# A change to a kernel

A Trainium2 kernel in raw Bass. Each change is traced through the code before it is run; then its result is given, and at the end why.

## The inputs

From the reference program:

~~~python
kernel_name = 'mk_metaformer_d1_conv_nhwc256_r4_10b186'
~~~

The reference program's inputs, by name, type and shape:

~~~text
x: float32 [32, 16, 16, 64]
L0_conv_w_q: float32 [1, 1, 64, 256]
L0_conv_w_k: float32 [1, 1, 64, 256]
L0_conv_w_v: float32 [1, 1, 64, 256]
L0_conv_w_local: float32 [3, 3, 256, 256]
L0_conv_b_local: float32 [256]
L0_conv_w_out: float32 [1, 1, 256, 64]
L0_conv_b_out: float32 [64]
L0_ffn_Wg: float32 [64, 8]
L0_ffn_bg: float32 [8]
L0_ffn_W1: float32 [8, 64, 256]
L0_ffn_b1: float32 [8, 256]
L0_ffn_W2: float32 [8, 256, 64]
L0_ffn_b2: float32 [8, 64]
~~~

## The kernel

This version passes the check below. Parts that the changes do not touch are left out, as marked.

~~~python
import numpy as np
import concourse.bass as bass
from concourse import mybir
from contextlib import ExitStack
F32 = mybir.dt.float32
F16 = mybir.dt.float16
U32 = mybir.dt.uint32
ACT = mybir.ActivationFunctionType
ALU = mybir.AluOpType
AX = mybir.AxisListType
B, HI, WI, C = 32, 16, 16, 64
HEADS, DK, WSZ = 8, 32, 8
HC = HEADS * DK
E, HID = 8, 256
P = 128
WT = WSZ * WSZ
NT = B * HI * WI // P
TG = 4
NG = NT // TG
GT = TG * P
IG = GT // (HI * WI)
PAIRS = HEADS // 2
EP = E // 2
TAPS = 9
PADW = WI + 2
CH = E * HID // P
EPS_C, EPS_T = 1e-6, 1e-5
SCALE = DK ** -0.5
XS = 16.0
WS = 16.0
def at(g, per, extra):
    i, off = g
    static = off * per + extra
    return static if i is None else i * (2 * per) + static
def sh(g, d):
    return (g[0], g[1] + d)
def real(g):
    return g[0] is not None or 0 <= g[1] < NG
def is_step(g, s):
    return g[0] is None and g[1] == s
def tile(g, u):
    return sh(g, u // TG), u % TG
def idx(g, per, extra=0):
    return at(g, per, extra)
def wait(eng, sem, value):
    if isinstance(value, int) and value <= 0:
        return
    eng.wait_ge(sem, value)
def steps(eng, body, first, last):
    for s in range(first, 4):
        body((None, s))
    with eng.Fori(2, NG // 2 - 1) as i:
        body((i, 0))
        body((i, 1))
    for s in range(NG - 2, last + 1):
        body((None, s))
def expert(c):
    return 2 * (c // 4) + c % 2, (c % 4) // 2
N2 = NT - 4 * TG
GATE = 21
def program(nc, x, w_q, w_k, w_v, w_local, b_local, w_out, b_out, wg, bg, w1, b1, w2, b2, out):
    ctx = ExitStack()
    with ctx:
        def sb(name, shape, dt=F32):
            return ctx.enter_context(nc.sbuf_tensor(name, shape, dt))
        def sem(name):
            return ctx.enter_context(nc.semaphore(name))
        ident = sb("ident", [P, P])
        ident16 = sb("ident16", [P, P], F16)
        iota8 = sb("iota8", [P, E])
        sel = sb("sel", [2 * E, EP, P], F16)
        wq_sb = sb("wq_sb", [C, HC])
        wk_sb = sb("wk_sb", [C, HC])
        wv_sb = sb("wv_sb", [C, HC])
        wqT = sb("wqT", [DK, HEADS, 2, C])
        wkT = sb("wkT", [DK, HEADS, C])
        wvTh = sb("wvTh", [DK, HEADS, C])
        wvT = sb("wvT", [P, 2, 2, C])
        wloc = sb("wloc", [P, 2, TAPS, HC])
        wo_sb = sb("wo_sb", [P, 2, C])
        wo_h = sb("wo_h", [DK, HEADS, C])
        vlT = sb("vlT", [P, TAPS, 2, P])
        rows = sb("rows", [23, P])
        cols = sb("cols", [P, 23])
        ybias = sb("ybias", [P, 1])
        bg_sb = sb("bg_sb", [P, E])
        g32 = sb("g32", [P, HEADS * C])
        g_hi = sb("g_hi", [P, HEADS * C], F16)
        g_lo = sb("g_lo", [P, HEADS * C], F16)
        cv32 = sb("cv32", [P, TAPS * C])
        cv = sb("cv", [P, TAPS, 2, C], F16)
        wvo = sb("wvo", [P, PAIRS, C])
        w1_sb = sb("w1_sb", [P, E * HID])
        w1_hi = sb("w1_hi", [P, E * HID], F16)
        w1_lo = sb("w1_lo", [P, E * HID], F16)
        wg_sb = sb("wg_sb", [P, E])
        wg_hl = sb("wg_hl", [P, 2, E], F16)
        w2_sb = sb("w2_sb", [P, E, 2, C])
        x_sb = sb("x_sb", [P, NT, C])
        x1 = sb("x1", [P, NT, C])
        st = sb("st", [P, NT, 6])
        mean = sb("mean", [P, NT])
        rstd = sb("rstd", [P, NT])
        va = sb("va", [P, NT])
        vb = sb("vb", [P, NT])
# ... lines 106 to 138 left out
        acc = sb("acc", [P, 2, GT])
        ob = sb("ob", [P, 2, TG, C])
        banks = [ctx.enter_context(nc.psum_tensor(f"bank{i}", [P, 512], F32)) for i in range(8)]
        wts = sem("wts")
        wts2 = sem("wts2")
        wlocs = sem("wlocs")
        ffnw = sem("ffnw")
        xl = [sem(f"xl{i}") for i in range(4)]
        idn = sem("idn")
        prep_pe = sem("prep_pe")
        prep_cp = sem("prep_cp")
        vl_ready = sem("vl_ready")
        dself = sem("dself")
        pself = sem("pself")
        aself = sem("aself")
        w1_ready = sem("w1_ready")
        sq_in = sem("sq_in")
        sq_done = sem("sq_done")
# ... lines 157 to 182 left out
        half_ready = sem("half_ready")
# ... lines 184 to 203 left out
        x_tiles = x.rearrange("(t p) d -> p t d", p=P)
# ... lines 205 to 211 left out
        hidb = [banks[i] for i in range(4)]
        outb = [banks[4], banks[5]]
        ring = [banks[6], banks[7]]
        def half(bank):
            return bank[:, 0:256].bitcast(F16)
        @block.sync
        def _(sp):
            QT = NT // 4
            sp.dma_start(wq_sb[:], w_q[0, 0]).then_inc(wts, 16)
            sp.dma_start(wk_sb[:], w_k[0, 0]).then_inc(wts, 16)
            sp.dma_start(wv_sb[:], w_v[0, 0]).then_inc(wts, 16)
            for q in range(4):
                sp.dma_start(x_sb[:, q * QT:(q + 1) * QT, :], x_tiles[:, q * QT:(q + 1) * QT, :]).then_inc(xl[q], 16)
                if q == 0:
                    for k in range(2):
                        sp.dma_start(wloc[:, k], w_local.rearrange("a b i o -> i (a b) o")[k * P:(k + 1) * P]).then_inc(wlocs, 16)
            for h in range(2):
                sp.dma_start(w1_sb[h * C:(h + 1) * C, :].rearrange("c (e n) -> c e n", e=E),
                             w1.rearrange("e c n -> c e n")).then_inc(ffnw, 16)
            sp.dma_start(w2_sb[:], w2.rearrange("e (k n) c -> n e k c", n=P)).then_inc(ffnw, 16)
            def body(g):
                prv = sh(g, -1)
                if real(prv):
                    b = prv[1] % 2
                    wait(sp, out_ready, at(prv, 1, 1))
                    sp.dma_start(out_tiles[:, bass.ds(idx(prv, TG), TG), :], ob[:, b]).then_inc(stored[b], 16)
            steps(sp, body, 0, NG)
            for b in range(2):
                sp.wait_ge(stored[b], 16 * (NG // 2))
        @block.gpsimd
        def _(pool):
            nc.gpsimd.memset(ident[:], 0.0).then_inc(pself, 1)
            nc.gpsimd.iota(iota8[:], [[1, E]], base=0, channel_multiplier=0,
                           allow_small_or_imprecise_dtypes=True).then_inc(idn, 1)
            pool.wait_ge(pself, 1)
            nc.gpsimd.affine_select(out=ident[:], in_=ident[:], compare_op=ALU.not_equal, fill=1.0, base=0,
                                    pattern=[[-1, P]], channel_multiplier=1).then_inc(idn, 1)
            pool.wait_ge(idn, 2)
            nc.gpsimd.tensor_copy(ident16[:], ident[:]).then_inc(idn, 1)
            nc.gpsimd.memset(xsp[:], 0.0).then_inc(zeroed, 1)
            nc.gpsimd.memset(bd[:], 0.0).then_inc(zeroed, 1)
            def body(g):
                if is_step(g, 2):
                    pool.wait_ge(w1_ready, 2)
                    nc.gpsimd.tensor_tensor(w1_lo[:], w1_sb[:], w1_hi[:], ALU.subtract).then_inc(w1_ready, 1)
                for u in range(TG):
                    t, v = tile(g, u)
                    if not real(t):
                        continue
                    wait(pool, rs_ready, at(t, TG, v + 1))
                    wait(pool, pt_done, at(t, TG, v - 1))
                    nc.gpsimd.tensor_tensor(pn[:, v % 2, :].rearrange("p (h j) -> p h j", h=HEADS), pe_[:, v % 2],
                                            rs[:, v % 2].unsqueeze(2).broadcast_to([P, HEADS, WT]),
                                            ALU.mult).then_inc(pn_ready, 1)
            steps(pool, body, 0, NG - 1)
            def experts(g):
                if not real(g):
                    return
                b = g[1] % 2
                wait(pool, f_done, at(g, 1, -1))
                wait(pool, yw_ready, at(g, EP, 2))
                nc.gpsimd.tensor_tensor(acc[:, b], yw[:, 0], yw[:, 1], ALU.add).then_inc(acc_ready, 1)
                for p in (2, 3):
                    wait(pool, yw_ready, at(g, EP, p + 1))
                    wait(pool, acc_ready, at(g, 3, p - 1))
                    nc.gpsimd.tensor_tensor(acc[:, b], acc[:, b], yw[:, p], ALU.add).then_inc(acc_ready, 1)
            steps(pool, experts, 0, NG - 1)
        @block.scalar
        def _(act):
            act.dma_start(wo_sb[:], w_out[0, 0].rearrange("(k i) o -> i k o", i=P)).then_inc(wts2, 16)
            act.dma_start(wo_h[:], w_out[0, 0].rearrange("(h d) o -> d h o", d=DK)).then_inc(wts2, 16)
            act.dma_start(rows[0:16, :], b1.rearrange("e (k n) -> (e k) n", n=P)).then_inc(wts2, 16)
            act.dma_start(rows[16:20, :], b2.rearrange("(p e) n -> p (e n)", e=2)).then_inc(wts2, 16)
            act.dma_start(rows[20:22, :], b_local.rearrange("(k n) -> k n", n=P)).then_inc(wts2, 16)
            act.dma_start(rows[22:23, 0:C], b_out.unsqueeze(0)).then_inc(wts2, 16)
            act.dma_start(rows[22:23, C:P], b_out.unsqueeze(0)).then_inc(wts2, 16)
            act.dma_start(bg_sb[:], bg.unsqueeze(0).broadcast_to([P, E])).then_inc(ffnw, 16)
            for h in range(2):
                act.dma_start(wg_sb[h * C:(h + 1) * C, :], wg).then_inc(ffnw, 16)
            act.wait_ge(prep_pe, 1)
            nc.scalar.copy(wkT[:], banks[1][0:DK, :].rearrange("p (h c) -> p h c", h=HEADS)).then_inc(prep_cp, 1)
            nc.scalar.copy(wvTh[:], banks[2][0:DK, :].rearrange("p (h c) -> p h c", h=HEADS)).then_inc(prep_cp, 1)
            act.wait_ge(sq_in, 1)
            nc.scalar.sqrt(vb[:, 0:NT // 4], va[:, 0:NT // 4]).then_inc(sq_done, 1)
            def body(g):
                nxt = sh(g, 1)
                if is_step(g, 0):
                    for k in range(TAPS):
                        act.wait_ge(prep_pe, 3 + k)
                        nc.scalar.copy(vlT[:, k], banks[2 + k % 2][:, 0:2 * P].rearrange("p (a b) -> p a b", a=2)).then_inc(vl_ready, 1)
                        if k == 4:
                            act.wait_ge(sq_in, 2)
                            nc.scalar.sqrt(vb[:, NT // 4:], va[:, NT // 4:]).then_inc(sq_done, 1)
                    act.wait_ge(prep_pe, 3 + TAPS)
                    nc.scalar.mul(cv32[:, 0:8 * C], banks[4][:], WS).then_inc(vl_ready, 1)
                    nc.scalar.mul(cv32[:, 8 * C:], banks[1][:, 0:C], WS).then_inc(vl_ready, 1)
                if is_step(g, 2):
                    act.wait_ge(ffnw, 16 * 6)
                    nc.scalar.mul(w1_sb[:], w1_sb[:], WS).then_inc(w1_ready, 1)
                    act.wait_ge(w1_ready, 1)
                    nc.scalar.copy(w1_hi[:], w1_sb[:]).then_inc(w1_ready, 1)
                if is_step(g, NG - 1):
                    act.wait_ge(sq_in, 3)
                    nc.scalar.sqrt(vb[:, 0:N2], va[:, 0:N2]).then_inc(sq_done, 1)
                for u in range(TG):
                    if real(nxt):
# ... lines 318 to 357 left out
            def experts(g):
                nxt = sh(g, 1)
                if is_step(g, 0):
                    act.wait_ge(sq_in, 4)
                    nc.scalar.sqrt(vb[:, N2:], va[:, N2:]).then_inc(sq_done, 1)
                for j in range(CH // 2):
                    if real(g):
                        for c in (2 * j, 2 * j + 1):
                            e, k = expert(c)
                            wait(act, h_done, at(g, CH, c + 1))
                            wait(act, ffn2_done, at(g, CH // 2, (c - 4) // 2 + 1))
                            nc.scalar.activation(hh[:, c % 4], hidb[c % 4][:], ACT.Gelu, scale=1.0 / (XS * WS),
                                                 bias=cols[:, 2 * e + k:2 * e + k + 1]).then_inc(gelu_ready, 1)
                    if j == 3 and real(nxt):
                        wait(act, gate_step, at(nxt, GATE, 7))
                        nc.scalar.activation(th[:, nxt[1] % 2], gap[:, nxt[1] % 2], ACT.Tanh, scale=0.5).then_inc(tanh_ready, 1)
                    if j == 5 and real(nxt):
                        wait(act, wt_done, at(nxt, 1, 1))
                        wait(act, wb_done, at(nxt, EP, -EP))
                        nc.scalar.copy(wdT[:, nxt[1] % 2], half(ring[1])[0:2 * E]).then_inc(wt_ready, 1)
                    if j in (6, 7) and real(nxt):
                        for p in (2 * (j - 6), 2 * (j - 6) + 1):
                            wait(act, wb_done, at(nxt, EP, p + 1))
                            wait(act, yw_ready, at(nxt, EP, -EP))
                            nc.scalar.copy(wb[:, nxt[1] % 2, p], ring[p % 2][:]).then_inc(wb_ready, 1)
            steps(act, experts, -1, NG - 1)
        @block.vector
        def _(dve):
            n = [0]
            def link(ins):
                n[0] += 1
                ins.then_inc(dself, 1)
                dve.wait_ge(dself, n[0])
            def rsqrt(eps, count, lo, hi):
                me, qe, mo, qo = (st[:, lo:hi, k] for k in (1, 2, 4, 5))
                m, r, a, b_, v = (t[:, lo:hi] for t in (mean, rstd, va, vb, vc))
                link(nc.vector.tensor_tensor(m, me, mo, ALU.add))
                link(nc.vector.tensor_tensor(a, me, mo, ALU.subtract))
                link(nc.vector.tensor_tensor(b_, qe, qo, ALU.add))
                link(nc.vector.tensor_scalar(m, m, 0.5, None, ALU.mult))
                link(nc.vector.tensor_tensor(a, a, a, ALU.mult))
                link(nc.vector.tensor_scalar(b_, b_, 1.0 / C, eps, ALU.mult, ALU.add))
                link(nc.vector.scalar_tensor_tensor(v, a, 0.25, b_, ALU.mult, ALU.add))
                nc.vector.tensor_copy(a, v).then_inc(sq_in, 1)
                dve.wait_ge(sq_done, count)
                link(nc.vector.reciprocal(r, b_))
                link(nc.vector.tensor_tensor(b_, r, r, ALU.mult))
                link(nc.vector.tensor_tensor(a, b_, v, ALU.mult))
                link(nc.vector.tensor_scalar(a, a, -0.5 * XS, 1.5 * XS, ALU.mult, ALU.add))
                link(nc.vector.tensor_tensor(r, r, a, ALU.mult))
            def statistics(q):
                dve.wait_ge(xl[q], 16)
                with dve.Fori(0, NT // 16) as i:
                    for v in range(4):
                        nc.vector.bn_stats(st[:, q * 16 + i * 4 + v, :], x_sb[:, q * 16 + i * 4 + v, :]).then_inc(half_ready, 1)
            dve.wait_ge(prep_pe, 1)
            nc.vector.tensor_copy(wqT[:], banks[0][0:DK, :].rearrange("p (h c) -> p h c", h=HEADS)
                                  .unsqueeze(2).broadcast_to([DK, HEADS, 2, C])).then_inc(prep_cp, 1)
            nc.vector.tensor_copy(wvT[:], banks[3][:, 0:2 * C].rearrange("p (k c) -> p k c", k=2)
                                  .unsqueeze(2).broadcast_to([P, 2, 2, C])).then_inc(prep_cp, 1)
            nc.vector.tensor_copy(cols[:], banks[3][:, 256:256 + 23]).then_inc(prep_cp, 1)
            dve.wait_ge(idn, 3)
            link(nc.vector.tensor_tensor(
                sel[:].rearrange("k p (e c) -> k (p e) c", e=2),
                ident[0:2 * E, 0:E].unsqueeze(2).broadcast_to([2 * E, E, C]),
                ident[0:2 * E, E:2 * E].unsqueeze(2).broadcast_to([2 * E, E, C]), ALU.add))
            dve.wait_ge(prep_pe, 2)
            link(nc.vector.tensor_scalar(g32[:], banks[4][:], WS, None, ALU.mult))
            link(nc.vector.tensor_copy(g_hi[:], g32[:]))
            link(nc.vector.tensor_tensor(g_lo[:], g32[:], g_hi[:], ALU.subtract))
            link(nc.vector.tensor_scalar(wvo[:], banks[5][:, 0:PAIRS * C].rearrange("p (a c) -> p a c", a=PAIRS),
                                         WS, None, ALU.mult))
            link(nc.vector.memset(ybias[:], 0.0))
            nc.vector.tensor_tensor(ybias[0:C, :], banks[5][0:C, 256:257], cols[0:C, 22:23], ALU.add).then_inc(prep_cp, 1)
            statistics(0)
            dve.wait_ge(half_ready, NT // 4)
            rsqrt(EPS_C, 1, 0, NT // 4)
            def normalise(g, src, dup, hb):
                b = g[1] % 2
                for v in range(TG):
                    o = xn[:, b, v] if dup else xn[:, b, v, 0]
                    i = src[:, idx(g, TG, v), :]
                    if dup:
                        i = i.unsqueeze(1).broadcast_to([P, 2, C])
                    ins = nc.vector.tensor_scalar(o, i, mean[:, bass.ds(idx(g, TG, v), 1)],
                                                  rstd[:, bass.ds(idx(g, TG, v), 1)], ALU.subtract, ALU.mult)
                ins.then_inc(half_ready, 1)
                wait(dve, half_ready, at(g, 2, hb + 1))
                nc.vector.tensor_copy(hl[:, b, :, 0, :], xn[:, b, :, 0, :]).then_inc(half_ready, 1)
                wait(dve, half_ready, at(g, 2, hb + 2))
                nc.vector.tensor_tensor(hl[:, b, :, 1, :], xn[:, b, :, 0, :], hl[:, b, :, 0, :],
                                        ALU.subtract).then_inc(norm_ready, 1)
            def body(g):
                nxt, prv2, nn = sh(g, 1), sh(g, -2), sh(g, 2)
                if is_step(g, 0):
                    for q in range(1, 4):
                        statistics(q)
                    dve.wait_ge(half_ready, NT + 2 * 2)
                    rsqrt(EPS_C, 2, NT // 4, NT)
                    dve.wait_ge(vl_ready, TAPS + 2)
                    cvt = cv32[:].rearrange("p (t c) -> p t c", t=TAPS)
                    link(nc.vector.tensor_copy(cv[:, :, 0, :], cvt))
                    nc.vector.tensor_tensor(cv[:, :, 1, :], cvt, cv[:, :, 0, :], ALU.subtract).then_inc(prep_cp, 1)
                if is_step(g, 3):
                    dve.wait_ge(ffnw, 16 * 6)
                    link(nc.vector.tensor_scalar(wg_sb[:], wg_sb[:], WS, None, ALU.mult))
                    link(nc.vector.tensor_copy(wg_hl[:, 0], wg_sb[:]))
                    nc.vector.tensor_tensor(wg_hl[:, 1], wg_sb[:], wg_hl[:, 0], ALU.subtract).then_inc(prep_cp, 1)
                if is_step(g, NG - 1):
                    dve.wait_ge(st_ready, N2 // TG)
                    rsqrt(EPS_T, 3, 0, N2)
                for u in range(TG):
                    t, v = tile(g, u)
                    if real(t):
# ... lines 472 to 476 left out
                        nc.vector.tensor_tensor(sc[:, v % 2], src, mx[:, v % 2].unsqueeze(2).broadcast_to([P, HEADS, WT]),
                                                ALU.subtract).then_inc(sub_ready, 1)
                    t, v = tile(g, u - 1)
                    if real(t):
# ... lines 481 to 495 left out
                    if u == 2 and real(prv2):
# ... lines 497 to 500 left out
                        xd = x1[:, bass.ds(idx(prv2, TG), TG), :]
                        nc.vector.tensor_tensor(tmp[:, b], src[:, :, 0], xs, ALU.add).then_inc(x1_ready, 1)
                        wait(dve, x1_ready, at(prv2, 2, 1))
                        nc.vector.tensor_tensor(xd, src[:, :, 1], tmp[:, b], ALU.add).then_inc(x1_ready, 1)
                        wait(dve, x1_ready, at(prv2, 2, 2))
                        for v in range(TG):
# ... lines 507 to 511 left out
                            wait(dve, z_done, at(g, TG, -TG))
                            nc.vector.tensor_copy(bt[:, g[1] % 2, k * TG:(k + 1) * TG],
                                                  turn[BTA + k][:].rearrange("p (a b) -> p a b", a=TG)).then_inc(bt_ready, 1)
                    if u == 3:
                        if real(nn):
                            wait(dve, xt32_done, at(nn, 1, -1))
                            normalise(nn, x_sb, True, NT // 4 if g[0] is None and g[1] < 0 else NT)
            steps(dve, body, -2, NG + 1)
            def experts(g):
                nxt, nn, prv = sh(g, 1), sh(g, 2), sh(g, -1)
# ... lines 522 to 524 left out
                def pair_out(t, p):
                    wait(dve, ffn2_done, at(t, CH // 2, 2 * p + 2))
                    wait(dve, wb_ready, at(t, EP, p + 1))
                    wait(dve, acc_ready, at(t, 3, (-2, -2, -1, 0)[p]))
                    nc.vector.scalar_tensor_tensor(yw[:, p], outb[p % 2][:], cols[:, 16 + p:17 + p], wb[:, t[1] % 2, p],
                                                   ALU.add, ALU.mult).then_inc(yw_ready, 1)
                halves = ring[0][:].rearrange("p (t k c) -> p t k c", t=TG, k=2)
                def residual_high():
                    wait(dve, f_done, at(prv, 1, 1))
                    nc.vector.tensor_tensor(tmp[:, prv[1] % 2], halves[:, :, 0], x1[:, bass.ds(idx(prv, TG), TG), :],
                                            ALU.add).then_inc(o_step, 1)
# ... lines 536 to 538 left out
                    def step(ins):
                        done[0] += 1
                        ins.then_inc(gate_step, 1)
                    def after():
                        wait(dve, gate_step, at(nxt, GATE, done[0]))
# ... lines 544 to 579 left out
                for j in range(CH // 2):
# ... lines 581 to 589 left out
                    if j == 3:
# ... lines 591 to 594 left out
                        if real(prv):
                            b = prv[1] % 2
                            wait(dve, stored[b], at(sh(prv, -b), 8, 0))
                            wait(dve, o_step, at(prv, 1, 1))
                            nc.vector.tensor_tensor(ob[:, b], halves[:, :, 1], tmp[:, b], ALU.add).then_inc(out_ready, 1)
                    if j == 7 and real(nn):
                        wait(dve, xt2_done, at(nn, 1, -1))
                        normalise(nn, x1, False, NT + 2 * NG)
            steps(dve, experts, -2, NG)
        @block.tensor
        def _(pe):
            pe.wait_ge(wts, 48)
            pe.wait_ge(idn, 2)
            pe.wait_ge(wts2, 16 * 7)
            for bank, w in ((banks[0], wq_sb), (banks[1], wk_sb), (banks[2], wv_sb)):
                for h in range(HEADS):
                    nc.tensor.transpose(bank[0:DK, h * C:(h + 1) * C], w[:, h * DK:(h + 1) * DK], ident[0:C, 0:C])
            for k in range(2):
                nc.tensor.transpose(banks[3][:, k * C:(k + 1) * C], wv_sb[:, k * P:(k + 1) * P], ident[0:C, 0:C])
            nc.tensor.transpose(banks[3][:, 256:256 + 23], rows[:], ident[0:23, 0:23]).then_inc(prep_pe, 1)
            pe.wait_ge(prep_cp, 5)
            for h in range(HEADS):
                nc.tensor.matmul(banks[4][:, h * C:(h + 1) * C], wqT[:, h].rearrange("p a c -> p (a c)"), wkT[:, h],
                                 start=True, stop=True)
            for h in range(HEADS):
                o = (h % 2) * C
                nc.tensor.matmul(banks[5][o:o + C, (h // 2) * C:(h // 2 + 1) * C], wvTh[:, h], wo_h[:, h],
                                 start=True, stop=True)
            for k in range(2):
                last = nc.tensor.matmul(banks[5][0:C, 256:257], wo_sb[:, k], cols[:, 20 + k:21 + k], start=(k == 0), stop=(k == 1))
            last.then_inc(prep_pe, 1)
            pe.wait_ge(prep_cp, 6)
            def conv_weights():
                pe.wait_ge(wlocs, 32)
                for k in range(TAPS):
                    if k >= 2:
                        pe.wait_ge(vl_ready, k - 1)
                    for oc in range(2):
                        for ic in range(2):
                            last = nc.tensor.matmul(banks[2 + k % 2][:, oc * P:(oc + 1) * P], wloc[:, ic, k, oc * P:(oc + 1) * P],
                                                    wvT[:, ic].rearrange("p a c -> p (a c)"), start=(ic == 0), stop=(ic == 1))
                    last.then_inc(prep_pe, 1)
                pe.wait_ge(vl_ready, TAPS)
                for k in range(TAPS):
                    for oc in range(2):
                        last = nc.tensor.matmul(banks[4 if k < 8 else 1][:, (k % 8) * C:(k % 8 + 1) * C], vlT[:, k, oc], wo_sb[:, oc],
                                                start=(oc == 0), stop=(oc == 1))
                last.then_inc(prep_pe, 1)
                pe.wait_ge(vl_ready, TAPS + 2)
            def do_a(nxt, pr):
                b = nxt[1] % 2
                bank = turn[a_turn[pr]]
                rhs = xsp[:, b, :, 1:1 + HI, 1:1 + WI]
                for hv, wsp in enumerate((g_hi, g_lo)):
                    last = nc.tensor.matmul(bank[:], wsp[:, pr * P:(pr + 1) * P], rhs, start=(hv == 0), stop=(hv == 1))
                last.then_inc(a_done, 1)
            def body(g):
# ... lines 652 to 654 left out
                for u in range(TG):
# ... lines 656 to 670 left out
                    if u == 0 and real(g):
                        for k in range(2):
                            if k == 0 and real(sh(g, -3)):
                                wait(pe, x1_ready, at(sh(g, -3), 2, 2))
                            if k == 1:
                                wait(pe, a_ready, at(g, PAIRS, 3))
                            for a in range(TG):
                                last = nc.tensor.transpose(turn[BTA + k][:, a * P:(a + 1) * P],
                                                           bd[:, g[1] % 2, k * TG + a].rearrange("p a j -> p (a j)"), ident[:])
                            last.then_inc(bt_done, 1)
                    if u == 1:
                        if real(prv):
                            wait(pe, y_ready, at(prv, 1, 0))
                            if is_step(prv, 0):
                                pe.wait_ge(prep_cp, 7)
                            for k in range(TAPS):
                                rhs = xsp[:, prv[1] % 2, :, k // 3:k // 3 + HI, k % 3:k % 3 + WI]
                                last = nc.tensor.matmul(attb[:], cv[:, k].rearrange("p a c -> p (a c)"), rhs,
                                                        start=(k == 0), stop=False, skip_group_check=True)
                            last.then_inc(conv_done, 1)
                        if real(nxt):
                            wait(pe, norm_ready, at(nxt, 1, 1))
                            wait(pe, a_ready, at(nxt, PAIRS, 0))
                            for k in range(TG):
                                last = nc.tensor.transpose(half(turn[X16])[:, k * P:(k + 1) * P],
# ... lines 696 to 701 left out
                            last.then_inc(xt32_done, 1)
                    if u == 2:
                        if real(nxt):
                            wait(pe, xsp_ready, at(nxt, 1, 1))
                            wait(pe, bt_ready, at(nxt, 2, 0))
                            do_a(nxt, 0)
                            do_a(nxt, 1)
# ... lines 709 to 748 left out
                        last.then_inc(z_done, 1)
            steps(pe, body, -1, NG + 1)
            pe.wait_ge(w1_ready, 3)
            pe.wait_ge(prep_cp, 8)
            def experts(g):
                nxt, prv = sh(g, 1), sh(g, -1)
                def ffn2(t, j):
                    for c in (2 * j, 2 * j + 1):
                        e, k = expert(c)
                        hf = (e % 2) * C
                        wait(pe, gelu_ready, at(t, CH, c + 1))
                        if k == 0 and c % 2 == 0:
                            wait(pe, yw_ready, at(t, EP, c // 4 - 1))
                        last = nc.tensor.matmul(outb[(c // 4) % 2][hf:hf + C, :], w2_sb[:, e, k], hh[:, c % 4],
                                                start=(k == 0), stop=(k == 1))
                    last.then_inc(ffn2_done, 1)
# ... lines 765 to 816 left out
_INS = ['x', 'L0_conv_w_q', 'L0_conv_w_k', 'L0_conv_w_v', 'L0_conv_w_local', 'L0_conv_b_local', 'L0_conv_w_out',
        'L0_conv_b_out', 'L0_ffn_Wg', 'L0_ffn_bg', 'L0_ffn_W1', 'L0_ffn_b1', 'L0_ffn_W2', 'L0_ffn_b2']
def kernel(**inputs):
# ... lines 820 to 823 left out
    for name in _INS:
# ... lines 825 to 828 left out
        args.append(nc.dram_tensor(f"in_{name}", a.shape, mybir.dt.from_np(a.dtype), kind="ExternalInput").ap())
    args.append(nc.dram_tensor("out", (B * HI * WI, C), F32, kind="ExternalOutput").ap())
# ... lines 831 to 834 left out
~~~

## The check

Each version is built for the chip and then run in the instruction-level simulator with its race detector on. The run must end, and the outputs must be finite and agree with the reference within bounds. A version can fail by a data race, a semaphore race, a deadlock, NaN or inf, wrong values, a read of memory that it has not written, or a refusal by the build. The simulator fills memory that was never written with NaN and refuses most reads of bytes that still belong to an earlier tile. The race detector takes semaphore waits and drains, with what follows from them, as order. Queue order serves between TensorE's matmuls and transposes, except in the row-tile case below; on another engine it does not order a compute instruction's write after an earlier compute instruction's read, whatever the distance. It also counts as data races, when nothing orders them, two engines on one PSUM bank and 32-partition quadrant, reads included; two matmuls from different row tiles of one tiling mode into one bank and quadrant; and two Pool instructions in which different Q7 cores both read or both write the same 16 partitions, the cores being counted from each operand's start partition. A wait on an engine's compute instruction covers its earlier compute instructions. Most reads of SBUF or PSUM bytes last written under another tensor's name are refused, padding included.

## Change 1, to the kernel above

~~~diff
--- before.py
+++ after.py
@@ -57,6 +57,8 @@
 def expert(c):
     return 2 * (c // 4) + c % 2, (c % 4) // 2
 N2 = NT - 4 * TG
+TP = (TAPS + 1) // 2
+QT = NT // 4
 GATE = 21
 def program(nc, x, w_q, w_k, w_v, w_local, b_local, w_out, b_out, wg, bg, w1, b1, w2, b2, out):
     ctx = ExitStack()
@@ -75,11 +77,12 @@
         wqT = sb("wqT", [DK, HEADS, 2, C])
         wkT = sb("wkT", [DK, HEADS, C])
         wvTh = sb("wvTh", [DK, HEADS, C])
-        wvT = sb("wvT", [P, 2, 2, C])
+        wvT = sb("wvT", [P, 2, C])
         wloc = sb("wloc", [P, 2, TAPS, HC])
         wo_sb = sb("wo_sb", [P, 2, C])
         wo_h = sb("wo_h", [DK, HEADS, C])
-        vlT = sb("vlT", [P, TAPS, 2, P])
+        vl = sb("vl", [P, TP, HC])
+        vlT = sb("vlT", [P, TP, 2, P])
         rows = sb("rows", [23, P])
         cols = sb("cols", [P, 23])
         ybias = sb("ybias", [P, 1])
@@ -87,7 +90,7 @@
         g32 = sb("g32", [P, HEADS * C])
         g_hi = sb("g_hi", [P, HEADS * C], F16)
         g_lo = sb("g_lo", [P, HEADS * C], F16)
-        cv32 = sb("cv32", [P, TAPS * C])
+        cv32 = sb("cv32", [C, TAPS * C])
         cv = sb("cv", [P, TAPS, 2, C], F16)
         wvo = sb("wvo", [P, PAIRS, C])
         w1_sb = sb("w1_sb", [P, E * HID])
@@ -139,18 +142,34 @@
         acc = sb("acc", [P, 2, GT])
         ob = sb("ob", [P, 2, TG, C])
         banks = [ctx.enter_context(nc.psum_tensor(f"bank{i}", [P, 512], F32)) for i in range(8)]
-        wts = sem("wts")
-        wts2 = sem("wts2")
+        wqkv_in = sem("wqkv_in")
+        wout_in = sem("wout_in")
         wlocs = sem("wlocs")
+        rows_in = sem("rows_in")
         ffnw = sem("ffnw")
         xl = [sem(f"xl{i}") for i in range(4)]
         idn = sem("idn")
-        prep_pe = sem("prep_pe")
-        prep_cp = sem("prep_cp")
+        wT_done = sem("wT_done")
+        qk_ready = sem("qk_ready")
+        v_ready = sem("v_ready")
+        g_done = sem("g_done")
+        g_ready = sem("g_ready")
+        wvo_done = sem("wvo_done")
+        wvo_ready = sem("wvo_ready")
+        vl_done = sem("vl_done")
         vl_ready = sem("vl_ready")
+        cols_done = sem("cols_done")
+        cols_ready = sem("cols_ready")
+        vlT_done = sem("vlT_done")
+        vlT_ready = sem("vlT_ready")
+        cw_done = sem("cw_done")
+        cw_ready = sem("cw_ready")
+        ybias_ready = sem("ybias_ready")
+        cv_ready = sem("cv_ready")
+        cv_in = sem("cv_in")
+        gatew_ready = sem("gatew_ready")
         dself = sem("dself")
         pself = sem("pself")
-        aself = sem("aself")
         w1_ready = sem("w1_ready")
         sq_in = sem("sq_in")
         sq_done = sem("sq_done")
@@ -212,23 +231,33 @@
         hidb = [banks[i] for i in range(4)]
         outb = [banks[4], banks[5]]
         ring = [banks[6], banks[7]]
+        vltb = [banks[0], banks[2], banks[3]]
         def half(bank):
             return bank[:, 0:256].bitcast(F16)
         @block.sync
         def _(sp):
-            QT = NT // 4
-            sp.dma_start(wq_sb[:], w_q[0, 0]).then_inc(wts, 16)
-            sp.dma_start(wk_sb[:], w_k[0, 0]).then_inc(wts, 16)
-            sp.dma_start(wv_sb[:], w_v[0, 0]).then_inc(wts, 16)
-            for q in range(4):
+            sp.dma_start(wq_sb[:], w_q[0, 0]).then_inc(wqkv_in, 16)
+            sp.dma_start(wk_sb[:], w_k[0, 0]).then_inc(wqkv_in, 16)
+            sp.dma_start(wv_sb[:], w_v[0, 0]).then_inc(wqkv_in, 16)
+            sp.dma_start(x_sb[:, 0:QT, :], x_tiles[:, 0:QT, :]).then_inc(xl[0], 16)
+            for k in range(2):
+                sp.dma_start(wloc[:, k], w_local.rearrange("a b i o -> i (a b) o")[k * P:(k + 1) * P]).then_inc(wlocs, 16)
+            sp.dma_start(rows[0:16, :], b1.rearrange("e (k n) -> (e k) n", n=P)).then_inc(rows_in, 16)
+            sp.dma_start(rows[16:20, :], b2.rearrange("(p e) n -> p (e n)", e=2)).then_inc(rows_in, 16)
+            sp.dma_start(rows[20:22, :], b_local.rearrange("(k n) -> k n", n=P)).then_inc(rows_in, 16)
+            for k in range(2):
+                sp.dma_start(rows[22:23, k * C:(k + 1) * C], b_out.unsqueeze(0)).then_inc(rows_in, 16)
+            for q in range(1, 4):
                 sp.dma_start(x_sb[:, q * QT:(q + 1) * QT, :], x_tiles[:, q * QT:(q + 1) * QT, :]).then_inc(xl[q], 16)
-                if q == 0:
-                    for k in range(2):
-                        sp.dma_start(wloc[:, k], w_local.rearrange("a b i o -> i (a b) o")[k * P:(k + 1) * P]).then_inc(wlocs, 16)
+            sp.dma_start(bg_sb[:], bg.unsqueeze(0).broadcast_to([P, E])).then_inc(ffnw, 16)
+            for h in range(2):
+                sp.dma_start(wg_sb[h * C:(h + 1) * C, :], wg).then_inc(ffnw, 16)
             for h in range(2):
                 sp.dma_start(w1_sb[h * C:(h + 1) * C, :].rearrange("c (e n) -> c e n", e=E),
                              w1.rearrange("e c n -> c e n")).then_inc(ffnw, 16)
             sp.dma_start(w2_sb[:], w2.rearrange("e (k n) c -> n e k c", n=P)).then_inc(ffnw, 16)
+            sp.wait_ge(cv_ready, 2)
+            sp.dma_start(cv[C:P], cv[0:C]).then_inc(cv_in, 16)
             def body(g):
                 prv = sh(g, -1)
                 if real(prv):
@@ -278,33 +307,35 @@
             steps(pool, experts, 0, NG - 1)
         @block.scalar
         def _(act):
-            act.dma_start(wo_sb[:], w_out[0, 0].rearrange("(k i) o -> i k o", i=P)).then_inc(wts2, 16)
-            act.dma_start(wo_h[:], w_out[0, 0].rearrange("(h d) o -> d h o", d=DK)).then_inc(wts2, 16)
-            act.dma_start(rows[0:16, :], b1.rearrange("e (k n) -> (e k) n", n=P)).then_inc(wts2, 16)
-            act.dma_start(rows[16:20, :], b2.rearrange("(p e) n -> p (e n)", e=2)).then_inc(wts2, 16)
-            act.dma_start(rows[20:22, :], b_local.rearrange("(k n) -> k n", n=P)).then_inc(wts2, 16)
-            act.dma_start(rows[22:23, 0:C], b_out.unsqueeze(0)).then_inc(wts2, 16)
-            act.dma_start(rows[22:23, C:P], b_out.unsqueeze(0)).then_inc(wts2, 16)
-            act.dma_start(bg_sb[:], bg.unsqueeze(0).broadcast_to([P, E])).then_inc(ffnw, 16)
-            for h in range(2):
-                act.dma_start(wg_sb[h * C:(h + 1) * C, :], wg).then_inc(ffnw, 16)
-            act.wait_ge(prep_pe, 1)
-            nc.scalar.copy(wkT[:], banks[1][0:DK, :].rearrange("p (h c) -> p h c", h=HEADS)).then_inc(prep_cp, 1)
-            nc.scalar.copy(wvTh[:], banks[2][0:DK, :].rearrange("p (h c) -> p h c", h=HEADS)).then_inc(prep_cp, 1)
+            act.dma_start(wo_h[:], w_out[0, 0].rearrange("(h d) o -> d h o", d=DK)).then_inc(wout_in, 16)
+            act.dma_start(wo_sb[:], w_out[0, 0].rearrange("(k i) o -> i k o", i=P)).then_inc(wout_in, 16)
+            act.wait_ge(wT_done, 1)
+            nc.scalar.copy(wkT[:], banks[1][0:DK, :].rearrange("p (h c) -> p h c", h=HEADS)).then_inc(qk_ready, 1)
+            act.wait_ge(wT_done, 2)
+            nc.scalar.copy(wvTh[:], banks[2][0:DK, :].rearrange("p (h c) -> p h c", h=HEADS)).then_inc(v_ready, 1)
+            nc.scalar.copy(wvT[:], banks[3][:, 0:2 * C].rearrange("p (k c) -> p k c", k=2)).then_inc(v_ready, 1)
             act.wait_ge(sq_in, 1)
-            nc.scalar.sqrt(vb[:, 0:NT // 4], va[:, 0:NT // 4]).then_inc(sq_done, 1)
+            nc.scalar.sqrt(vb[:, 0:QT], va[:, 0:QT]).then_inc(sq_done, 1)
             def body(g):
                 nxt = sh(g, 1)
                 if is_step(g, 0):
-                    for k in range(TAPS):
-                        act.wait_ge(prep_pe, 3 + k)
-                        nc.scalar.copy(vlT[:, k], banks[2 + k % 2][:, 0:2 * P].rearrange("p (a b) -> p a b", a=2)).then_inc(vl_ready, 1)
-                        if k == 4:
-                            act.wait_ge(sq_in, 2)
-                            nc.scalar.sqrt(vb[:, NT // 4:], va[:, NT // 4:]).then_inc(sq_done, 1)
-                    act.wait_ge(prep_pe, 3 + TAPS)
-                    nc.scalar.mul(cv32[:, 0:8 * C], banks[4][:], WS).then_inc(vl_ready, 1)
-                    nc.scalar.mul(cv32[:, 8 * C:], banks[1][:, 0:C], WS).then_inc(vl_ready, 1)
+                    for j in range(2):
+                        act.wait_ge(vl_done, j + 1)
+                        nc.scalar.copy(vl[:, 2 * j:2 * j + 2], banks[2 + j][:].rearrange("p (m o) -> p m o", m=2)).then_inc(vl_ready, 1)
+                    act.wait_ge(vl_done, 3)
+                    nc.scalar.copy(vl[0:C, TP - 1], banks[4][0:C, 0:HC]).then_inc(vl_ready, 1)
+                    for j in range(2):
+                        act.wait_ge(vlT_done, j + 1)
+                        nc.scalar.copy(vlT[:, 2 * j:2 * j + 2], vltb[j][:].rearrange("p (m a c) -> p m a c", m=2, a=2)).then_inc(vlT_ready, 1)
+                    act.wait_ge(vlT_done, 3)
+                    nc.scalar.copy(vlT[:, TP - 1, :, 0:C], vltb[2][:, 0:2 * C].rearrange("p (a c) -> p a c", a=2)).then_inc(vlT_ready, 1)
+                    act.wait_ge(cw_done, 1)
+                    nc.scalar.mul(cv32[:, 0:8 * C], banks[4][0:C, :], WS).then_inc(cw_ready, 1)
+                    act.wait_ge(cw_done, 2)
+                    nc.scalar.mul(cv32[:, 8 * C:], banks[3][0:C, 0:C], WS).then_inc(cw_ready, 1)
+                if is_step(g, 2):
+                    act.wait_ge(sq_in, 2)
+                    nc.scalar.sqrt(vb[:, QT:], va[:, QT:]).then_inc(sq_done, 1)
                 if is_step(g, 2):
                     act.wait_ge(ffnw, 16 * 6)
                     nc.scalar.mul(w1_sb[:], w1_sb[:], WS).then_inc(w1_ready, 1)
@@ -388,7 +419,7 @@
                 n[0] += 1
                 ins.then_inc(dself, 1)
                 dve.wait_ge(dself, n[0])
-            def rsqrt(eps, count, lo, hi):
+            def rsqrt(eps, count, lo, hi, between=None):
                 me, qe, mo, qo = (st[:, lo:hi, k] for k in (1, 2, 4, 5))
                 m, r, a, b_, v = (t[:, lo:hi] for t in (mean, rstd, va, vb, vc))
                 link(nc.vector.tensor_tensor(m, me, mo, ALU.add))
@@ -399,6 +430,8 @@
                 link(nc.vector.tensor_scalar(b_, b_, 1.0 / C, eps, ALU.mult, ALU.add))
                 link(nc.vector.scalar_tensor_tensor(v, a, 0.25, b_, ALU.mult, ALU.add))
                 nc.vector.tensor_copy(a, v).then_inc(sq_in, 1)
+                if between:
+                    between()
                 dve.wait_ge(sq_done, count)
                 link(nc.vector.reciprocal(r, b_))
                 link(nc.vector.tensor_tensor(b_, r, r, ALU.mult))
@@ -407,31 +440,19 @@
                 link(nc.vector.tensor_tensor(r, r, a, ALU.mult))
             def statistics(q):
                 dve.wait_ge(xl[q], 16)
-                with dve.Fori(0, NT // 16) as i:
-                    for v in range(4):
-                        nc.vector.bn_stats(st[:, q * 16 + i * 4 + v, :], x_sb[:, q * 16 + i * 4 + v, :]).then_inc(half_ready, 1)
-            dve.wait_ge(prep_pe, 1)
+                for v in range(q * QT, (q + 1) * QT):
+                    nc.vector.bn_stats(st[:, v, :], x_sb[:, v, :]).then_inc(half_ready, 1)
+            def split_g():
+                dve.wait_ge(g_done, 1)
+                link(nc.vector.tensor_scalar(g32[:], banks[4][:], WS, None, ALU.mult))
+                link(nc.vector.tensor_copy(g_hi[:], g32[:]))
+                nc.vector.tensor_tensor(g_lo[:], g32[:], g_hi[:], ALU.subtract).then_inc(g_ready, 1)
+            dve.wait_ge(wT_done, 1)
             nc.vector.tensor_copy(wqT[:], banks[0][0:DK, :].rearrange("p (h c) -> p h c", h=HEADS)
-                                  .unsqueeze(2).broadcast_to([DK, HEADS, 2, C])).then_inc(prep_cp, 1)
-            nc.vector.tensor_copy(wvT[:], banks[3][:, 0:2 * C].rearrange("p (k c) -> p k c", k=2)
-                                  .unsqueeze(2).broadcast_to([P, 2, 2, C])).then_inc(prep_cp, 1)
-            nc.vector.tensor_copy(cols[:], banks[3][:, 256:256 + 23]).then_inc(prep_cp, 1)
-            dve.wait_ge(idn, 3)
-            link(nc.vector.tensor_tensor(
-                sel[:].rearrange("k p (e c) -> k (p e) c", e=2),
-                ident[0:2 * E, 0:E].unsqueeze(2).broadcast_to([2 * E, E, C]),
-                ident[0:2 * E, E:2 * E].unsqueeze(2).broadcast_to([2 * E, E, C]), ALU.add))
-            dve.wait_ge(prep_pe, 2)
-            link(nc.vector.tensor_scalar(g32[:], banks[4][:], WS, None, ALU.mult))
-            link(nc.vector.tensor_copy(g_hi[:], g32[:]))
-            link(nc.vector.tensor_tensor(g_lo[:], g32[:], g_hi[:], ALU.subtract))
-            link(nc.vector.tensor_scalar(wvo[:], banks[5][:, 0:PAIRS * C].rearrange("p (a c) -> p a c", a=PAIRS),
-                                         WS, None, ALU.mult))
-            link(nc.vector.memset(ybias[:], 0.0))
-            nc.vector.tensor_tensor(ybias[0:C, :], banks[5][0:C, 256:257], cols[0:C, 22:23], ALU.add).then_inc(prep_cp, 1)
+                                  .unsqueeze(2).broadcast_to([DK, HEADS, 2, C])).then_inc(qk_ready, 1)
             statistics(0)
-            dve.wait_ge(half_ready, NT // 4)
-            rsqrt(EPS_C, 1, 0, NT // 4)
+            dve.wait_ge(half_ready, QT)
+            rsqrt(EPS_C, 1, 0, QT, split_g)
             def normalise(g, src, dup, hb):
                 b = g[1] % 2
                 for v in range(TG):
@@ -449,20 +470,35 @@
                                         ALU.subtract).then_inc(norm_ready, 1)
             def body(g):
                 nxt, prv2, nn = sh(g, 1), sh(g, -2), sh(g, 2)
+                if is_step(g, -1):
+                    dve.wait_ge(wvo_done, 1)
+                    nc.vector.tensor_scalar(wvo[:], banks[0][:, 0:PAIRS * C].rearrange("p (a c) -> p a c", a=PAIRS),
+                                            WS, None, ALU.mult).then_inc(wvo_ready, 1)
                 if is_step(g, 0):
-                    for q in range(1, 4):
-                        statistics(q)
-                    dve.wait_ge(half_ready, NT + 2 * 2)
-                    rsqrt(EPS_C, 2, NT // 4, NT)
-                    dve.wait_ge(vl_ready, TAPS + 2)
+                    dve.wait_ge(cols_done, 1)
+                    nc.vector.tensor_copy(cols[:], banks[1][:, 0:23]).then_inc(cols_ready, 1)
+                    link(nc.vector.memset(ybias[:], 0.0))
+                    dve.wait_ge(cw_done, 2)
+                    dve.wait_ge(cols_ready, 1)
+                    nc.vector.tensor_tensor(ybias[0:C, :], banks[1][0:C, 256:257], cols[0:C, 22:23], ALU.add).then_inc(ybias_ready, 1)
+                    dve.wait_ge(cw_ready, 2)
                     cvt = cv32[:].rearrange("p (t c) -> p t c", t=TAPS)
-                    link(nc.vector.tensor_copy(cv[:, :, 0, :], cvt))
-                    nc.vector.tensor_tensor(cv[:, :, 1, :], cvt, cv[:, :, 0, :], ALU.subtract).then_inc(prep_cp, 1)
+                    nc.vector.tensor_copy(cv[0:C, :, 0, :], cvt).then_inc(cv_ready, 1)
+                    dve.wait_ge(cv_ready, 1)
+                    nc.vector.tensor_tensor(cv[0:C, :, 1, :], cvt, cv[0:C, :, 0, :], ALU.subtract).then_inc(cv_ready, 1)
+                if is_step(g, 2):
+                    dve.wait_ge(half_ready, NT + 2 * 4)
+                    rsqrt(EPS_C, 2, QT, NT)
                 if is_step(g, 3):
                     dve.wait_ge(ffnw, 16 * 6)
                     link(nc.vector.tensor_scalar(wg_sb[:], wg_sb[:], WS, None, ALU.mult))
                     link(nc.vector.tensor_copy(wg_hl[:, 0], wg_sb[:]))
-                    nc.vector.tensor_tensor(wg_hl[:, 1], wg_sb[:], wg_hl[:, 0], ALU.subtract).then_inc(prep_cp, 1)
+                    nc.vector.tensor_tensor(wg_hl[:, 1], wg_sb[:], wg_hl[:, 0], ALU.subtract).then_inc(gatew_ready, 1)
+                    dve.wait_ge(idn, 3)
+                    nc.vector.tensor_tensor(
+                        sel[:].rearrange("k p (e c) -> k (p e) c", e=2),
+                        ident[0:2 * E, 0:E].unsqueeze(2).broadcast_to([2 * E, E, C]),
+                        ident[0:2 * E, E:2 * E].unsqueeze(2).broadcast_to([2 * E, E, C]), ALU.add).then_inc(gatew_ready, 1)
                 if is_step(g, NG - 1):
                     dve.wait_ge(st_ready, N2 // TG)
                     rsqrt(EPS_T, 3, 0, N2)
@@ -512,10 +548,12 @@
                             wait(dve, z_done, at(g, TG, -TG))
                             nc.vector.tensor_copy(bt[:, g[1] % 2, k * TG:(k + 1) * TG],
                                                   turn[BTA + k][:].rearrange("p (a b) -> p a b", a=TG)).then_inc(bt_ready, 1)
+                    if is_step(g, 1) and u < 3:
+                        statistics(u + 1)
                     if u == 3:
                         if real(nn):
                             wait(dve, xt32_done, at(nn, 1, -1))
-                            normalise(nn, x_sb, True, NT // 4 if g[0] is None and g[1] < 0 else NT)
+                            normalise(nn, x_sb, True, QT if g[0] is None and g[1] < 1 else NT)
             steps(dve, body, -2, NG + 1)
             def experts(g):
                 nxt, nn, prv = sh(g, 1), sh(g, 2), sh(g, -1)
@@ -603,44 +641,67 @@
             steps(dve, experts, -2, NG)
         @block.tensor
         def _(pe):
-            pe.wait_ge(wts, 48)
+            pe.wait_ge(wqkv_in, 48)
             pe.wait_ge(idn, 2)
-            pe.wait_ge(wts2, 16 * 7)
             for bank, w in ((banks[0], wq_sb), (banks[1], wk_sb), (banks[2], wv_sb)):
                 for h in range(HEADS):
-                    nc.tensor.transpose(bank[0:DK, h * C:(h + 1) * C], w[:, h * DK:(h + 1) * DK], ident[0:C, 0:C])
+                    last = nc.tensor.transpose(bank[0:DK, h * C:(h + 1) * C], w[:, h * DK:(h + 1) * DK], ident[0:C, 0:C])
+                if w is wk_sb:
+                    last.then_inc(wT_done, 1)
             for k in range(2):
-                nc.tensor.transpose(banks[3][:, k * C:(k + 1) * C], wv_sb[:, k * P:(k + 1) * P], ident[0:C, 0:C])
-            nc.tensor.transpose(banks[3][:, 256:256 + 23], rows[:], ident[0:23, 0:23]).then_inc(prep_pe, 1)
-            pe.wait_ge(prep_cp, 5)
+                last = nc.tensor.transpose(banks[3][:, k * C:(k + 1) * C], wv_sb[:, k * P:(k + 1) * P], ident[0:C, 0:C])
+            last.then_inc(wT_done, 1)
+            pe.wait_ge(qk_ready, 2)
             for h in range(HEADS):
-                nc.tensor.matmul(banks[4][:, h * C:(h + 1) * C], wqT[:, h].rearrange("p a c -> p (a c)"), wkT[:, h],
-                                 start=True, stop=True)
+                last = nc.tensor.matmul(banks[4][:, h * C:(h + 1) * C], wqT[:, h].rearrange("p a c -> p (a c)"), wkT[:, h],
+                                        start=True, stop=True)
+            last.then_inc(g_done, 1)
+            pe.wait_ge(v_ready, 2)
+            pe.wait_ge(idn, 3)
+            pe.wait_ge(wout_in, 32)
             for h in range(HEADS):
                 o = (h % 2) * C
-                nc.tensor.matmul(banks[5][o:o + C, (h // 2) * C:(h // 2 + 1) * C], wvTh[:, h], wo_h[:, h],
-                                 start=True, stop=True)
-            for k in range(2):
-                last = nc.tensor.matmul(banks[5][0:C, 256:257], wo_sb[:, k], cols[:, 20 + k:21 + k], start=(k == 0), stop=(k == 1))
-            last.then_inc(prep_pe, 1)
-            pe.wait_ge(prep_cp, 6)
+                last = nc.tensor.matmul(banks[0][o:o + C, (h // 2) * C:(h // 2 + 1) * C], wvTh[:, h], wo_h[:, h],
+                                        start=True, stop=True)
+            last.then_inc(wvo_done, 1)
             def conv_weights():
                 pe.wait_ge(wlocs, 32)
+                for j in range(2):
+                    for hf in range(2):
+                        for ic in range(2):
+                            last = nc.tensor.matmul(banks[2 + j][hf * C:(hf + 1) * C, :], wvT[:, ic],
+                                                    wloc[:, ic, 4 * j + hf:4 * j + hf + 3:2, :], start=(ic == 0), stop=(ic == 1))
+                    last.then_inc(vl_done, 1)
+                pe.wait_ge(g_ready, 1)
+                for ic in range(2):
+                    last = nc.tensor.matmul(banks[4][0:C, 0:HC], wvT[:, ic], wloc[:, ic, TAPS - 1], start=(ic == 0), stop=(ic == 1))
+                last.then_inc(vl_done, 1)
+                pe.wait_ge(rows_in, 16 * 5)
+                nc.tensor.transpose(banks[1][:, 0:23], rows[:], ident[0:23, 0:23]).then_inc(cols_done, 1)
+                pe.wait_ge(wvo_ready, 1)
+                for m in range(TP):
+                    pe.wait_ge(vl_ready, m // 2 + 1)
+                    if m == 2:
+                        pe.wait_ge(vl_ready, 3)
+                    n = P if m < TP - 1 else C
+                    for k in range(2):
+                        o = (m % 2) * 2 * P + k * n
+                        last = nc.tensor.transpose(vltb[m // 2][:, o:o + n], vl[0:n, m, k * P:(k + 1) * P], ident[0:n, 0:n])
+                    if m % 2 == 1 or m == TP - 1:
+                        last.then_inc(vlT_done, 1)
+                pe.wait_ge(cols_ready, 1)
+                for k in range(2):
+                    nc.tensor.matmul(banks[1][0:C, 256:257], wo_sb[:, k], cols[:, 20 + k:21 + k], start=(k == 0), stop=(k == 1))
                 for k in range(TAPS):
-                    if k >= 2:
-                        pe.wait_ge(vl_ready, k - 1)
+                    pe.wait_ge(vlT_ready, k // 4 + 1)
                     for oc in range(2):
-                        for ic in range(2):
-                            last = nc.tensor.matmul(banks[2 + k % 2][:, oc * P:(oc + 1) * P], wloc[:, ic, k, oc * P:(oc + 1) * P],
-                                                    wvT[:, ic].rearrange("p a c -> p (a c)"), start=(ic == 0), stop=(ic == 1))
-                    last.then_inc(prep_pe, 1)
-                pe.wait_ge(vl_ready, TAPS)
-                for k in range(TAPS):
-                    for oc in range(2):
-                        last = nc.tensor.matmul(banks[4 if k < 8 else 1][:, (k % 8) * C:(k % 8 + 1) * C], vlT[:, k, oc], wo_sb[:, oc],
+                        last = nc.tensor.matmul(banks[4 if k < 8 else 3][0:C, (k % 8) * C:(k % 8 + 1) * C],
+                                                vlT[:, k // 2, oc, (k % 2) * C:(k % 2 + 1) * C], wo_sb[:, oc],
                                                 start=(oc == 0), stop=(oc == 1))
-                last.then_inc(prep_pe, 1)
-                pe.wait_ge(vl_ready, TAPS + 2)
+                    if k >= 7:
+                        last.then_inc(cw_done, 1)
+                pe.wait_ge(cw_ready, 2)
+                pe.wait_ge(ybias_ready, 1)
             def do_a(nxt, pr):
                 b = nxt[1] % 2
                 bank = turn[a_turn[pr]]
@@ -682,7 +743,7 @@
                         if real(prv):
                             wait(pe, y_ready, at(prv, 1, 0))
                             if is_step(prv, 0):
-                                pe.wait_ge(prep_cp, 7)
+                                pe.wait_ge(cv_in, 16)
                             for k in range(TAPS):
                                 rhs = xsp[:, prv[1] % 2, :, k // 3:k // 3 + HI, k % 3:k % 3 + WI]
                                 last = nc.tensor.matmul(attb[:], cv[:, k].rearrange("p a c -> p (a c)"), rhs,
@@ -702,6 +763,8 @@
                             last.then_inc(xt32_done, 1)
                     if u == 2:
                         if real(nxt):
+                            if is_step(nxt, 0):
+                                pe.wait_ge(g_ready, 1)
                             wait(pe, xsp_ready, at(nxt, 1, 1))
                             wait(pe, bt_ready, at(nxt, 2, 0))
                             do_a(nxt, 0)
@@ -749,7 +812,7 @@
                         last.then_inc(z_done, 1)
             steps(pe, body, -1, NG + 1)
             pe.wait_ge(w1_ready, 3)
-            pe.wait_ge(prep_cp, 8)
+            pe.wait_ge(gatew_ready, 2)
             def experts(g):
                 nxt, prv = sh(g, 1), sh(g, -1)
                 def ffn2(t, j):
~~~

### Trace

1. Hunks in order.
 - Constants `TP`=5 and `QT`=16.
 - SBUF: `wvT` [P,2,C], new `vl`, `vlT` [P,5,2,P], `cv32` on 64 partitions.
 - `prep_pe`, `prep_cp`, `wts`, `wts2` and `aself` give way to single-purpose semaphores.
 - `vltb` = banks 0, 2, 3.
 - Sync: loads regrouped; adds the DMA `cv[C:P]` <- `cv[0:C]`.
 - Scalar: new prep copies; second sqrt moved to step 2.
 - Vector: `between` hook, `split_g`, unrolled statistics; `wvo` at step -1, cols/ybias/cv at step 0, rsqrt 2 at step 2, sel at step 3, statistics 1 to 3 inside step 1, new `hb`.
 - Tensor: prep reordered, wvo product in bank 0, `conv_weights` rewritten, waits on `cv_in`, `g_ready`, `gatew_ready`.

2. DMA counts. `wqkv_in` gets three increments of 16, waited at 48. `wout_in` gets two, waited at 32. `rows_in` gets b1, b2, b_local and two b_out, so 80 = `16 * 5`. `ffnw` gets bg, two wg, two w1 and w2, so 96 = `16 * 6`. Every wait takes the full sum, which the Trainium skill (DMA: Bandwidth & Descriptors) requires before data counts as landed.

3. First prep stage. The transposes write banks 0 and 1, and `if w is wk_sb` increments `wT_done` to 1. Vector reads bank 0 and Scalar bank 1 while PE writes banks 2 and 3. `wT_done` 2 follows bank 3, and Scalar then copies `wvTh` and `wvT`. The G product waits for `qk_ready` 2, one from each engine, so only the total meets it. It writes bank 4. The wvo product writes bank 0; its previous reader, the `wqT` copy, is under `qk_ready` 2. `wvTh` is under `v_ready` 2, `wo_h` under `wout_in` 32.

4. Can `split_g` inside rsqrt deadlock? Vector has already incremented `qk_ready` and `sq_in`. Scalar copies `wkT`, then `wvTh` and `wvT`, and only then waits for `sq_in` 1. PE needs no statistics for G, so `g_done` arrives. The `link` counter still rises one per instruction, with its wait directly behind it. No cycle.

5. half_ready, by hand. `statistics(0)` leaves 16. nn=0 (step -2): increment to 17, wait 0+16+1=17; copy to 18, wait 18. nn=1 reaches 20. nn=2 at step 0: `g[1] < 1` gives hb=16, wait 4+17=21, count 21; it ends at 22. Step 1 adds 48 at u=0,1,2, giving 70. nn=3 at u=3 has hb=64: increment to 71, wait 6+65=71; ends at 72. Step 2 waits for `NT + 2 * 4` = 72. nn=4 waits 8+65=73 against 73. In the loop, i=2 and g=(2,0) give nn=(2,2), at = 2*4+2*2+65 = 77; the count after nn=4 and nn=5 is 76, then 77. Exact throughout.

6. Are mean and rstd ready where normalise uses them? nn=0..3 cover tiles 0 to 15, filled by `rsqrt(EPS_C, 1, 0, QT, split_g)`. nn=4 starts at tile 16 in step 2, u=3, and the second rsqrt heads step 2. The bn_stats results for tiles 16 to 63 are covered by the wait for 72. The x1 statistics that rewrite `st` start with prv2=0 at step 2, u=2, behind the linked reads.

7. Second sqrt. Scalar waits for `sq_in` 2 at the head of step 2; Vector raises it at the head of its step 2. Could Scalar need a later Vector result to finish step 1? The printed `is_step(g, NG - 1)` pair has the same alignment on both engines. Part of Scalar's body is left out, but of the sqrts Vector's step 1 needs only the first. `sq_done` 2 orders the later writes of va and vb.

8. `conv_weights`, first products. `wloc[:, ic, 4j+hf:4j+hf+3:2, :]`: j=0 hf=0 gives taps 0,2; hf=1 gives 1,3; j=1 hf=1 gives 5,7, in bounds. The moving size is 2*256=512, one bank. Output partitions are 0:64 and 64:128. Would the second half's start clear the first? The PSUM page of the Trainium skill limits the clear to the written quadrants, and these differ. Each ic pair also closes before the next opens. Thus `vl[hf*64+c, m]` is tap 2m+hf. Tap 8 goes to bank 4 after `g_ready`, so Vector's read of G is over.

9. Transposes. m=0,1 go to bank 0 columns 0,128 and 256,384 after `wvo_ready`. m=2,3 go to bank 2, whose Scalar read is under `vl_ready` 1. m=4 goes to bank 3 columns 0 and 64 with n=64; the read of bank 3 is under `vl_ready` 2, and `vl[0:C, 4]` is under 3. `vlT_done` rises after m=1, 3 and 4, matching the three copies. The rearrange gives m=2, a=2, c=128, which fits offsets `(m % 2) * 2 * P + k * n`. For m=4 it is a=2, c=64. The unwritten `vl[64:,4]` and `vlT[:,4,:,64:]` are never read.

10. Final products. k=0..3 wait for `vlT_ready` 1, 4..7 for 2, k=8 for 3. The stationary operand picks m=k//2, half k%2, which is tap k. k=0..7 write bank 4 rows 0:64, whose tap-8 read is under `vl_ready` 3. k=8 writes bank 3 after `vlT_ready` 3. Scalar reads bank 4 at `cw_done` 1 while PE writes bank 3: different banks. Values equal the former product, with the same WS.

11. Bank 1. The rows transpose writes columns 0:23; Scalar's `wkT` read is under `qk_ready`. Vector copies cols, PE waits for `cols_ready` and writes column 256. Vector reads it after `cw_done` 2, which covers earlier PE instructions. Then `ybias_ready` is waited at the end. Vector gets `cw_ready` 2 from Scalar, which needs only PE; PE needs `cols_ready`, raised before Vector waits for `cw_done`. No cycle.

12. Do main-loop banks clash with wvo in bank 0 or the early prep? The `turn` mapping is left out. PE's step -1 writes only `turn` banks in the printed lines, and the old `conv_weights` already wrote banks 2 and 3 with no bank wait at its start. Bank 0 and bank 4 at step -1 cannot be fully settled. On leaving `conv_weights`, reads of banks 0 to 4 are all under waited semaphores.

13. cv. Vector writes both halves on partitions 0:64, waits for `cv_ready` 1 between, and Sync waits for 2. The copy [64,9,2,64] fills 64:128, as the old duplicated `wvT` did. PE waits for `cv_in` 16 at step 1 before the first conv product. All Sync loads are issued before this wait, so none is stuck behind it.

14. Late consumers. `g_hi`/`g_lo` have the wait before `do_a` for nxt=0. cols reaches the Scalar experts through PE's `cols_ready` wait. ybias is under PE's wait before step 0 continues. wg_hl and sel are under `gatew_ready` 2, both increments from Vector, waited only at the total. `ident16` is under `idn` 3. SBUF changes by +5120-4096-512=+512 bytes; no total can be formed.

15. Weighing: counts, taps, layouts and waits agree in the printed code. The riskiest access is `vltb[0]`/wvo in bank 0, closed by `pe.wait_ge(wvo_ready, 1)` and `vlT_ready`, with the unseen `turn` map as the residual doubt. The forecast is a pass.

Verdict before the run: it passes the check (chance of passing: 84 in 100).

### Result

The version passed the check.

## Why change 1 passed

A near version failed with a data race:

~~~text
PsumBankConflict: PSUM bank conflict (core 0): DVE READ(bank1) and the earlier Activation READ(bank1) both use PSUM bank 1, partitions 0-31, and nothing orders them: the earlier instruction is Activation instruction #19 and engine DVE is only synchronized with Activation instructions through #17.
Prior Instruction I-392 : ACT Activation wait:S[cw_done]>=2 out=[dt.float32@cv32_set+512:[[576, 64], [1, 64]]] in=[dt.float32@bank1_set:[[512, 64], [1, 64]], 0, 16, 0] func=ActivationFunctionType.Identity  update:S[cw_ready]++1
[cut]
~~~

From that version to this one:

~~~diff
--- before.py
+++ after.py
@@ -333,5 +333,5 @@
                     nc.scalar.mul(cv32[:, 0:8 * C], banks[4][0:C, :], WS).then_inc(cw_ready, 1)
                     act.wait_ge(cw_done, 2)
-                    nc.scalar.mul(cv32[:, 8 * C:], banks[1][0:C, 0:C], WS).then_inc(cw_ready, 1)
+                    nc.scalar.mul(cv32[:, 8 * C:], banks[3][0:C, 0:C], WS).then_inc(cw_ready, 1)
                 if is_step(g, 2):
                     act.wait_ge(sq_in, 2)
@@ -696,5 +696,5 @@
                     pe.wait_ge(vlT_ready, k // 4 + 1)
                     for oc in range(2):
-                        last = nc.tensor.matmul((banks[4] if k < 8 else banks[1])[0:C, (k % 8) * C:(k % 8 + 1) * C],
+                        last = nc.tensor.matmul(banks[4 if k < 8 else 3][0:C, (k % 8) * C:(k % 8 + 1) * C],
                                                 vlT[:, k // 2, oc, (k % 2) * C:(k % 2 + 1) * C], wo_sb[:, oc],
                                                 start=(oc == 0), stop=(oc == 1))
~~~

The change moves the bias product from bank 5 to bank 1, where Vector reads it with `banks[1][0:C, 256:257]` after `dve.wait_ge(cw_done, 2)`. Scalar is released by the same value, `act.wait_ge(cw_done, 2)`, to scale tap 8. Nothing orders these two reads; Vector's `dve.wait_ge(cw_ready, 2)` comes only after the ybias instruction.

They are safe because tap 8 lies in another bank: `banks[4 if k < 8 else 3]` is written, and Scalar reads `banks[3][0:C, 0:C]`. Scalar's other nearby read, of bank 4 after `cw_done` 1, is in neither bank.

The near version kept tap 8 in bank 1. Its message names Scalar's read of bank 1 under `cw_done` >= 2 and a later DVE read of bank 1 on partitions 0-31. The DVE instruction itself is cut; it is likely the ybias add. Distinct columns, 0:64 and 256, do not help.

The deciding rule is in the check's text and the message, and the Trainium skill's PSUM page agrees: two engines on one bank and quadrant collide, reads against reads included. The passing kernel before the change also read tap 8 from bank 1, but its ybias add read bank 5, ordered earlier through `prep_pe` 2 and `prep_cp` 6.

On a chip. No chip run of this version is shown, and a pass in the simulator leaves that open.

The trace in hindsight. The forecast was right. Step 10 has tap 8 in bank 3 and step 11 has Vector reading bank 1 after `cw_done` 2, so the facts are present, but no step sets Scalar's read beside Vector's under that shared wait. Step 15 ranks bank 0 as riskiest, while the near run failed on bank 1. The recounted values hold: `half_ready` 72, 73 and 77, and SBUF +5120-4096-512 = +512 bytes per partition. Step 12 rested on the left-out `turn` map and step 7 partly on left-out Scalar lines; the pass settles both for the simulator only.

To carry over. When a change moves prep results into new PSUM banks, list every pair of engines released by the same semaphore value and check that they read different banks or quadrants, or that a further wait orders one read after the other; disjoint columns and read-only access do not separate them.
